# A change to a kernel

A Trainium2 kernel in raw Bass. Each change is traced through the code before it is run; then its result is given, and at the end why.

## The inputs

From the reference program:

~~~python
kernel_name = 'mk_macaron_d1_jaxref_r4_90f700'
~~~

The reference program's inputs, by name, type and shape:

~~~text
L0_attn_hidden: float32 [4, 1024, 256]
L0_attn_norm1_w: float32 [256]
L0_attn_norm2_w: float32 [256]
L0_attn_g_wq: float32 [256, 256]
L0_attn_g_kv_down: float32 [256, 64]
L0_attn_g_k_up: float32 [64, 64]
L0_attn_g_v_up: float32 [64, 64]
L0_attn_g_wo: float32 [256, 256]
L0_attn_l_wq: float32 [256, 256]
L0_attn_l_wk: float32 [256, 64]
L0_attn_l_wv: float32 [256, 64]
L0_attn_l_wo: float32 [256, 256]
L0_ffn_sim_matrix: float32 [256, 8]
L0_ffn_gates: float32 [8]
L0_ffn_q_proj: float32 [8, 256, 128]
L0_ffn_k_proj: float32 [8, 256, 128]
L0_ffn_v_proj: float32 [8, 256, 128]
L0_ffn_o_proj: float32 [8, 128, 256]
~~~

## The kernel

This version passes the check below. Parts that the changes do not touch are left out, as marked.

~~~python
import concourse.bass as bass
from concourse import mybir
from contextlib import ExitStack
P = 128
B, S, C = 4, 1024, 256
TILES = S // P
CT = C // P
HALF = 512
E, D = 8, 128
H, KVH, HD = 16, 4, 16
LAT = 64
WIN = 64
QK = (H + KVH) * HD
QKV = QK + KVH * HD
GW = LAT + H * HD
LW = QKV
AW = GW + LW + 2 * C
SPAN = P + WIN
XM = 4
PR = 6
LAG = 2
MASKED = -30000.0
K_ID, K_NEG, K_WIN, K_TRI8, K_COS = 0, 128, 256, 256 + SPAN, 256 + SPAN + 64
K_TRI = K_COS + 4 * 64
K_ALL = K_TRI + 128
F32, F16, F32R, I32 = mybir.dt.float32, mybir.dt.float16, mybir.dt.float32r, mybir.dt.int32
ALU, ACT, AX = mybir.AluOpType, mybir.ActivationFunctionType, mybir.AxisListType
class Mem:
    def __init__(self, nc, ctx):
        def sb(name, shape, dt=F32):
            return ctx.enter_context(nc.sbuf_tensor(name, shape, dt))
        self.const = sb("const", [P, K_ALL])
        self.ident16 = sb("ident16", [P, P], F16)
        self.zeros16 = sb("zeros16", [P, P], F16)
        self.win16 = sb("win16", [P, 2, SPAN], F16)
        self.tri16 = sb("tri16", [P, P], F16)
# ... lines 37 to 39 left out
        self.o_lo = sb("o_lo", [P, E * C], F32R)
        self.a_hi = sb("a_hi", [P, CT, AW], F32R)
        self.a_lo = sb("a_lo", [P, CT, AW], F32R)
        self.kv_up = sb("kv_up", [LAT, 2 * KVH * HD])
        self.sn_hi = sb("sn_hi", [P, CT, E], F32R)
        self.sn_lo = sb("sn_lo", [P, CT, E], F32R)
        self.sig = sb("sig", [P, E])
        self.norm_w = sb("norm_w", [P, 2, CT])
        self.xa = sb("xa", [P, TILES, C])
# ... lines 49 to 61 stand in the diff
        assert (word + words) * 4 <= self.arena_bytes, (name, word + words)
        self.views += 1
        return self.nc.alloc_sbuf_tensor_at(f"{name}_{self.views}", [P, n], dt, offset=self.base + 4 * word, align_bytes=4)[:]
    def carve(self, *parts):
        word, views = 0, {}
        for name, n, dt in parts:
            views[name] = self.at(name, word, n, dt)
            word += n // 2 if dt == F16 else n
        return views
class Chain:
    def __init__(self, eng, sem):
        self.eng, self.sem, self.n = eng, sem, 0
    def done(self, ins):
        self.n += 1
        ins.then_inc(self.sem, 1)
    def wait(self):
        self.eng.wait_ge(self.sem, self.n)
    def link(self, ins):
        self.done(ins)
        self.wait()
def semaphores(nc, ctx, stage, names):
    return {name: ctx.enter_context(nc.semaphore(f"{stage}_{name}")) for name in names.split()}
def rsqrt(nc, chain, out, t, x):
    chain.link(nc.vector.tensor_scalar(t.bitcast(I32), x.bitcast(I32), 1, None, ALU.logical_shift_right))
    chain.link(nc.vector.tensor_scalar(out.bitcast(I32), t.bitcast(I32), -1.0, float(0x5F3759DF), ALU.mult, ALU.add))
    for _ in range(3):
        chain.link(nc.vector.scalar_tensor_tensor(t, out, -0.5, out, ALU.mult, ALU.mult))
        chain.link(nc.vector.tensor_tensor(t, t, x, ALU.mult))
        last = nc.vector.scalar_tensor_tensor(out, t, 1.5, out, ALU.add, ALU.mult)
        chain.link(last)
SETUP_SEMS = "const w oo aw misc cast stage hi chain pchain pre sq exp"
def setup(nc, m, q, ins):
# ... lines 94 to 101 left out
    with nc.Block() as block:
        @block.sync
        def _(sp):
            sp.dma_start(m.const[:], ins["const"]).then_inc(q["const"], 16)
            sp.dma_start(sim, ins["L0_ffn_sim_matrix"].rearrange("(t p) e -> p t e", p=P)).then_inc(q["misc"], 16)
# ... lines 107 to 110 left out
            sp.dma_start(gt, ins["L0_ffn_gates"].partition_broadcast(P)).then_inc(q["misc"], 16)
            for i, n in enumerate(("q", "k", "v")):
                sp.dma_start(wst[:, i], ins[f"L0_ffn_{n}_proj"].rearrange("e (t p) d -> p (e t) d", p=P)).then_inc(q["w"], 16)
            sp.dma_start(v["ost"].rearrange("p (e c) -> p e c", e=E),
                         ins["L0_ffn_o_proj"].rearrange("e d c -> d e c")).then_inc(q["oo"], 16)
# ... lines 116 to 128 left out
        def _(act):
# ... lines 130 to 137 left out
            nc.scalar.activation(gt, gt, ACT.Exp, scale=-1.0).then_inc(q["exp"], 1)
            act.wait_ge(q["w"], 48)
            nc.scalar.copy(m.w_hi[:], wst).then_inc(q["hi"], 1)
            act.wait_ge(q["oo"], 16)
            nc.scalar.copy(m.o_hi[:], v["ost"]).then_inc(q["hi"], 1)
            act.wait_ge(q["cast"], 4)
            nc.scalar.copy(m.a_hi[:], ast).then_inc(q["hi"], 1)
        @block.vector
        def _(dve):
            chain = Chain(dve, q["chain"])
            dve.wait_ge(q["misc"], 64)
            nc.vector.tensor_tensor(sq, sim, sim, ALU.mult).then_inc(q["sq"], 1)
            dve.wait_ge(q["const"], 16)
# ... lines 151 to 161 left out
            for t in range(CT):
                for i, (a, n) in enumerate(((0, GW), (GW, LW))):
                    nc.vector.tensor_scalar(ast[:, t, a:a + n], ast[:, t, a:a + n], m.norm_w[:, i, t:t + 1], None,
                                            ALU.mult).then_inc(q["cast"], 1)
# ... lines 166 to 168 left out
            dve.wait_ge(q["hi"], 1)
            nc.vector.tensor_tensor(m.w_lo[:], wst, m.w_hi[:].bitcast(F32), ALU.subtract)
            dve.wait_ge(q["hi"], 2)
            nc.vector.tensor_tensor(m.o_lo[:], v["ost"], m.o_hi[:].bitcast(F32), ALU.subtract)
            dve.wait_ge(q["hi"], 3)
# ... lines 174 to 181 left out
def layernorm(nc, m, dve, chain, x, out, ready, done):
    var, rstd, t_ = (m.small[:, i, :] for i in (0, 1, 4))
    for h in range(2):
        ready(h)
        r = slice(4 * h, 4 * h + 4)
        for t in range(4 * h, 4 * h + 4):
            chain.done(nc.vector.bn_stats(m.stats[:, t, :], x[:, t, :]))
        chain.wait()
        for t in range(4 * h, 4 * h + 4):
            chain.done(nc.vector.bn_aggr(m.mv[:, t, :], m.stats[:, t, :]))
        chain.wait()
        chain.link(nc.vector.tensor_scalar(var[:, r], m.mv[:, r, 1], 1e-5, None, ALU.add))
        rsqrt(nc, chain, rstd[:, r], t_[:, r], var[:, r])
# ... lines 195 to 200 stand in the diff
                                  m.const[:, K_ID:K_ID + P])
    return ins
def three_pass(nc, out, w_hi, w_lo, x_hi, x_lo, first, last):
    nc.tensor.matmul(out, w_hi, x_hi, start=first, stop=False)
    nc.tensor.matmul(out, w_lo, x_hi, start=False, stop=False)
    return nc.tensor.matmul(out, w_hi, x_lo, start=False, stop=last)
def ffn(nc, m, q, b, x_dram, out_dram, first):
    x, out = (m.xa, m.xb) if first else (m.xb, m.xa)
    v = m.carve(("xmh", XM * CT * HALF, F32R), ("xml", XM * CT * HALF, F32R), ("qt", S, F32), ("kt", S, F32),
# ... lines 210 to 222 left out
    qt, kt, vt, at_hi, at_lo, cnt, rsum, nmax, rinv = (v[n] for n in
        ("qt", "kt", "vt", "at_hi", "at_lo", "cnt", "rsum", "nmax", "rinv"))
    ps = m.ps
    var, rstd, ss, rn = (m.small[:, i, :] for i in range(4))
    XB = [0, 1]
    LG = 2
    MB = [2, 3]
    QB = [4, 5, 6]
    VB = [0, 3]
    EARLY = 2
    AB = [7, 4]
# ... lines 234 to 238 left out
    before = [sum(len(chunks(j)) for j in range(i)) for i in range(TILES + 1)]
    def scores_of(i):
        bank = score_bank(i)
        return (ps[:, bank:bank + 2, :] if i >= 4 else ps[:, bank:bank + 1, :]).rearrange("p b n -> p (b n)")
    early = {0: "v0", 1: "s0 s1", 2: "t0 s2", 3: "t1 s3", 4: "t2", 5: "t3 a0", 6: "o0", 7: "o1"}
# ... lines 244 to 248 left out
    with nc.Block() as block:
        @block.sync
        def _(sp):
            if first:
                for h, s in enumerate((q["x0"], q["x1"])):
                    sp.dma_start(x[:, 4 * h:4 * h + 4, :],
                                 x_dram[bass.ds(b, 1), h * HALF:(h + 1) * HALF, :].rearrange("b (t p) c -> p (b t) c", p=P)).then_inc(s, 16)
# ... lines 256 to 377 left out
            def exponentials(i):
                act.wait_ge(q["nm"], i + 1)
                if i >= 2:
                    act.wait_ge(q["ptc"], before[i - 1])
                nc.scalar.activation(pp[:, i % 2, 0:(i + 1) * P], scores_of(i)[:, 0:(i + 1) * P], ACT.Exp, bias=nmax[:, i:i + 1],
                                     accum_out=rsum[:, i:i + 1]).then_inc(q["exp"], 1)
# ... lines 384 to 393 left out
        def _(pe):
# ... lines 395 to 426 left out
            def values(h):
                pe.wait_ge(q["ev"], 3 * h + 3)
                for t in range(4):
                    last = nc.tensor.transpose(ps[:, VB[h], t * P:(t + 1) * P], vt[:, t * P:(t + 1) * P], m.const[:, K_ID:K_ID + P])
                last.then_inc(q["vt"], 1)
            def scores(i):
                pe.wait_ge(q["ev"], 6 if i >= 4 else 3)
                if i == 5:
                    pe.wait_ge(q["atl"], 1)
                if i >= 2:
                    pe.wait_ge(q["exp"], i - 1)
                n = (i + 1) * P
                for a in range(0, n, HALF):
                    z = min(n, a + HALF)
                    last = nc.tensor.matmul(ps[:, score_bank(i) + a // HALF, 0:z - a], qt[:, i * P:(i + 1) * P], kt[:, a:z],
                                            start=True, stop=True)
                last.then_inc(q["s"], 1)
            def turn_probs(j):
# ... lines 445 to 449 left out
                for c, (k0, k1) in enumerate(chunks(j)):
# ... lines 451 to 453 left out
                    for k in range(k0, k1):
                        last = nc.tensor.transpose(ps[:, probs_bank(n), (k - k0) * P:(k - k0 + 1) * P],
                                                   pp[:, j % 2, k * P:(k + 1) * P], m.const[:, K_ID:K_ID + P])
                    last.then_inc(q["ptc"], 1)
            def attend(h):
# ... lines 459 to 461 left out
                keys = 4 * h + 4
                for k in range(keys):
                    q0 = max(0, k - 4 * h) * P
                    last = nc.tensor.matmul(ps[:, AB[h], q0:HALF], vv[:, k, :], pt[h][:, k, q0:HALF], start=k == 0, stop=k == keys - 1)
                last.then_inc(q["pv"], 1)
            def outputs(j):
                pe.wait_ge(q["atl"], j // 4 + 1)
                if j == EARLY:
                    pe.wait_ge(q["v"], 2)
                for ep in range(4):
                    z = 4 * j + ep
                    if z >= 2:
                        pe.wait_ge(q["z"], 2 * (z - 1))
                    r, c = slice(j * P, (j + 1) * P), slice(2 * ep * C, (2 * ep + 2) * C)
                    three_pass(nc, ps[:, out_bank(z), :], at_hi[:, r], at_lo[:, r], m.o_hi[:, c], m.o_lo[:, c], True, True).then_inc(q["zz"], 1)
            work = {"v": values, "s": scores, "t": turn_probs, "a": attend, "o": outputs}
            pe.wait_ge(q["m"], 1)
            mask_rows(0)
            for n in range(2 * E):
                if n + 1 < 2 * E:
                    mask_rows(n + 1)
                project(n)
# ... lines 484 to 841 stand in the diff
        m = Mem(nc, ctx)
        qs = semaphores(nc, ctx, "setup", SETUP_SEMS)
        qf, qa = semaphores(nc, ctx, "ffn", FFN_SEMS), semaphores(nc, ctx, "att", ATT_SEMS)
        x = ins["L0_attn_hidden"]
        setup(nc, m, qs, ins)
        with nc.Fori(0, B) as b:
            ffn(nc, m, qf, b, x, out, True)
            clear(nc, qf)
# ... lines 850 to 874 left out
def kernel(**inputs):
# ... lines 876 to 879 left out
    arrays, ins = {}, {}
    for name in _INS:
        a = np.ascontiguousarray(inputs[name])
        arrays[f"in_{name}"] = a
        ins[name] = nc.dram_tensor(f"in_{name}", a.shape, mybir.dt.from_np(a.dtype), kind="ExternalInput").ap()
    arrays["in_const"] = constants()
    ins["const"] = nc.dram_tensor("in_const", (P, K_ALL), F32, kind="ExternalInput").ap()
# ... lines 887 to 890 left out
~~~

## The check

Each version is built for the chip and then run in the instruction-level simulator with its race detector on. The run must end, and the outputs must be finite and agree with the reference within bounds. A version can fail by a data race, a semaphore race, a deadlock, NaN or inf, wrong values, a read of memory that it has not written, or a refusal by the build. The simulator fills memory that was never written with NaN and refuses most reads of bytes that still belong to an earlier tile. The race detector takes semaphore waits and drains, with what follows from them, as order. Queue order serves between TensorE's matmuls and transposes, except in the row-tile case below; on another engine it does not order a compute instruction's write after an earlier compute instruction's read, whatever the distance. It also counts as data races, when nothing orders them, two engines on one PSUM bank and 32-partition quadrant, reads included; two matmuls from different row tiles of one tiling mode into one bank and quadrant; and two Pool instructions in which different Q7 cores both read or both write the same 16 partitions, the cores being counted from each operand's start partition. A wait on an engine's compute instruction covers its earlier compute instructions. Most reads of SBUF or PSUM bytes last written under another tensor's name are refused, padding included.

## Change 1, to the kernel above

~~~diff
--- before.py
+++ after.py
@@ -49,13 +49,16 @@
         self.xb = sb("xb", [P, TILES, C])
         self.xn = sb("xn", [P, TILES, C])
         self.xt_hi = sb("xt_hi", [P, CT, S], F32R)
+        lo_base = nc.sbuf_base
         self.xt_lo = sb("xt_lo", [P, CT, S], F32R)
         self.stats = sb("stats", [P, TILES, 6])
         self.mv = sb("mv", [P, TILES, 2])
         self.small = sb("small", [P, 8, TILES])
+        self.rc = sb("rc", [P, 16])
         self.arena_bytes = 78 * 1024
         self.nc, self.base, self.views = nc, nc.sbuf_base, 0
         sb("arena", [P, self.arena_bytes // 4])
+        self.at_xt_lo = nc.alloc_sbuf_tensor_at("at_xt_lo", [P, CT, S], F32, offset=lo_base, align_bytes=4)
         self.ps = ctx.enter_context(nc.psum_tensor("ps", [P, 8, HALF], F32))
     def at(self, name, word, n, dt=F32):
         words = n // 2 if dt == F16 else n
@@ -195,6 +198,10 @@
         for t in range(4 * h, 4 * h + 4):
             done(nc.vector.tensor_scalar(out[:, t, :], x[:, t, :], m.mv[:, t, 0:1], rstd[:, t:t + 1],
                                          ALU.subtract, ALU.mult))
+def normed_mean_square(nc, m, chain, out):
+    rstd = m.small[:, 1, :]
+    chain.link(nc.vector.tensor_tensor(out, m.mv[:, :, 1], rstd, ALU.mult))
+    chain.link(nc.vector.tensor_tensor(out, out, rstd, ALU.mult))
 def transpose_rows(nc, m, pe, src, h, ct, bank):
     for t in range(4):
         ins = nc.tensor.transpose(m.ps[:, bank, t * P:t * P + P], src[:, 4 * h + t, ct * P:ct * P + P],
@@ -484,358 +491,385 @@
                 if n >= E:
                     run(work, early[n - E])
             run(work, late)
-ATT_SEMS = ("chain pchain achain u ss xn tr hi lo lat pj qkv sqd rsq rsp qn hlh hl va kz qtr qt kt s e "
+ATT_SEMS = ("chain pchain u ss rs tr hi lo lat latc pj qkv sqd rsq rsp qn hlh hl va qkt qkc s e "
             "at att an tr2 hi2 lo2 o r used")
 def attention(nc, m, q, local):
-    v = m.carve(("qkv", TILES * QKV, F32), ("t", 4 * QK, F32), ("rot", TILES * QK, F32),
-                ("qe", 4 * H * 4 * HD, F16), ("ke", 4 * KVH * 8 * HD, F16), ("qt", TILES * S, F16), ("kz", KVH * 2 * S, F16),
-                ("va", TILES * KVH * 32, F32), ("sums", 4 * (H + KVH), F32), ("guess", 4 * (H + KVH), F32), ("norms", 4 * (H + KVH), F32))
+    HS = H + KVH
+    HP = TILES // 2
+    v = m.carve(("qkv", TILES * QKV, F32), ("rot", TILES * QK, F32), ("t", HP * QK, F32), ("qe", HP * H * 4 * HD, F16),
+                ("ke", HP * KVH * 8 * HD, F16), ("qt", TILES * S, F16), ("kt", KVH * S, F16), ("va", TILES * KVH * 32, F32),
+                ("sums", HP * HS, F32), ("guess", HP * HS, F32), ("norms", HP * HS, F32), ("early", 2 * HP * QK, F32))
     U = m.xa
     qkv = v["qkv"].rearrange("p (t n) -> p t n", t=TILES)
     rot = v["rot"].rearrange("p (t n) -> p t n", t=TILES)
-    qn = v["t"][:, 0:4 * H * HD].rearrange("p (n d) -> p n d", d=HD)
-    kn = v["t"][:, 4 * H * HD:].rearrange("p (n d) -> p n d", d=HD)
+    qn = v["t"][:, 0:HP * H * HD].rearrange("p (n d) -> p n d", d=HD)
+    kn = v["t"][:, HP * H * HD:].rearrange("p (n d) -> p n d", d=HD)
     qe = v["qe"].rearrange("p (n s d) -> p n s d", s=4, d=HD)
     ke = v["ke"].rearrange("p (n z s d) -> p n z s d", z=2, s=4, d=HD)
     qt = v["qt"].rearrange("p (r n) -> p r n", r=H // 2)
-    kz = v["kz"].rearrange("p (g s n) -> p g s n", g=KVH, s=2)
+    kt = v["kt"].rearrange("p (g n) -> p g n", g=KVH)
     va = v["va"].rearrange("p (t g d) -> p t g d", t=TILES, g=KVH)
-    pr = m.at("pr", 0, PR * 2 * HALF).rearrange("p (r j n) -> p r j n", r=PR, j=2)
-    at = m.at("at", TILES * QKV + 4 * QK + TILES * QK, 2 * HALF).rearrange("p (r n) -> p r n", r=2)
-    rc = m.at("rc", PR * 2 * HALF, 16).rearrange("p (t h) -> p t h", t=4)
-    lat_t = m.at("lat", TILES * QKV + 4 * QK, S)[0:LAT, :]
-    var, rstd, ss, rs = (m.small[:, i, :] for i in range(4))
+    place = [("early", 0), ("early", 1), ("qkv", 0), ("qkv", 1), ("qkv", 2), ("rot", 0)]
+    pr = [v[name][:, i * 2 * HALF:(i + 1) * 2 * HALF].rearrange("p (j n) -> p j n", j=2) for name, i in place]
+    rot_t = v["early"][:, 0:HP * QK]
+    qt_word = TILES * QKV + TILES * QK + HP * QK + HP * H * 2 * HD + HP * KVH * 4 * HD
+    squares = [v["early"][:, HP * QK:2 * HP * QK], m.at("sq1", qt_word, HP * QK)]
+    lat_t = m.at("lat", qt_word + HP * QK, S)[0:LAT, :]
+    row_junk = m.at("junk", qt_word, TILES * C).rearrange("p (t c) -> p t c", t=TILES)
+    at = [m.at_xt_lo[:, i, HALF:] for i in range(2)]
+    ms, ss, rs, guess8 = (m.small[:, i, :] for i in (6, 2, 3, 4))
+    rc = m.rc[:].rearrange("p (t h) -> p t h", t=4)
     ps, ps16 = m.ps, m.ps[:].bitcast(F16)
     cos = m.const[:, K_COS + 128 * local:K_COS + 128 * local + 64].rearrange("p (t f) -> p t f", t=TILES)
     sin = m.const[:, K_COS + 128 * local + 64:K_COS + 128 * local + 128].rearrange("p (t f) -> p t f", t=TILES)
-    HS = H + KVH
     def rotary(h):
-        r, shape = slice(4 * h, 4 * h + 4), [P, 4, HS, HD // 2]
+        r, shape = slice(HP * h, HP * h + HP), [P, HP, HS, HD // 2]
         pair = qkv[:, r, 0:QK].rearrange("p t (h f z) -> p t h f z", h=HS, z=2)
         to = rot[:, r, :].rearrange("p t (h f z) -> p t h f z", h=HS, z=2)
         cb, sb_ = (x[:, r, :].unsqueeze(2).to_broadcast(shape) for x in (cos, sin))
         return pair[:, :, :, :, 0], pair[:, :, :, :, 1], to, cb, sb_
     wo = GW + LW + (C if local else 0)
-    XB, JB, LB = [0, 1], [2, 3], [4, 5]
-    TB, KB = [4, 5], [6, 7]
+    XB, JB, LB = [0, 1, 6, 7], [2, 3], [4, 5]
+    QKB = [6, 4, 5, 7, 0, 1] + 6 * [7]
+    PIECES = [("k", 0), ("q", 0), ("q", 1), ("k", 2), ("q", 2), ("q", 3), ("k", 4), ("k", 6), ("q", 4), ("q", 5), ("q", 6), ("q", 7)]
     SB, VB, AB = [0, 2], [4, 5], 6
-    OB = [0, 1]
-    steps = []
-    for g in range(KVH):
-        if local:
-            for k in range(TILES):
-                steps.append((g, 0, k, None, k * P, min(SPAN, S - k * P), True))
-        else:
-            for h in range(2):
-                for k in range(4 * h + 4):
-                    for a in range(2):
-                        q0 = max(k * P, h * HALF)
-                        steps.append((g, h, k, a, q0, (h + 1) * HALF - q0, k >= 4 * h))
-    unit_end = {}
-    for n, (g, h, k, a, q0, w, diag) in enumerate(steps):
-        if local and k == 3:
-            unit_end[2 * g] = n + 1
-        if k == (TILES - 1 if local else 4 * h + 3):
-            unit_end[2 * g + (1 if local else h)] = n + 1
+    OB = [7, 7, 0, 1]
+    steps, unit_end = [], []
     per = 1 if local else 2
+    for h in range(2):
+        for g in range(KVH):
+            for k in range(4 * h + 4):
+                a0, a1 = max(k * P, h * HALF), (h + 1) * HALF
+                if local:
+                    a1 = min(a1, k * P + SPAN)
+                for a in range(per):
+                    if a1 > a0:
+                        steps.append((g, h, k, a, a0, a1 - a0, a0 - k * P))
+            unit_end.append(len(steps))
+    plan, pending = [], []
+    side = [("q", j) for j in range(6, 12)]
+    start = 5 if not local else 6
+    for i, n in enumerate(range(0, len(steps) + LAG * per, per)):
+        if unit_end[3] <= n < unit_end[3] + per:
+            plan += side
+            side = []
+        if n < len(steps):
+            plan.append(("s", n))
+        if n >= LAG * per:
+            done = n - LAG * per + per
+            plan.append(("p", done - per))
+            plan += [("t", u) for u in pending]
+            if pending == [3]:
+                side = [("x", 0), ("x", 1), ("o", 0), ("o", 1)]
+            pending = [u for u, end in enumerate(unit_end) if end == done]
+            plan += [("u", u) for u in pending]
+        if i >= start and side:
+            plan.append(side.pop(0))
+    plan += [("t", u) for u in pending] + side
+    def follow(work):
+        for kind, i in plan:
+            if kind in work:
+                work[kind](i)
     with nc.Block() as block:
         @block.gpsimd
         def _(pool):
             chain = Chain(pool, q["pchain"])
-            nc.gpsimd.memset(kz[64:128, :, 0, :], 0.0).then_inc(q["kz"], 1)
-            pool.wait_ge(q["kz"], 1)
-            nc.gpsimd.memset(kz[0:64, :, 1, :], 0.0).then_inc(q["kz"], 1)
-            pool.wait_ge(q["kz"], 2)
             chain.link(nc.gpsimd.memset(va, 0.0))
             chain.link(nc.gpsimd.memset(va[:, :, :, HD:HD + 1], 1.0))
             for h in range(2):
-                r = slice(4 * h, 4 * h + 4)
-                pool.wait_ge(q["qkv"], 4 * h + 4)
+                r = slice(HP * h, HP * h + HP)
+                pool.wait_ge(q["qkv"], HP * h + HP)
                 even, odd, to, cb, sb_ = rotary(h)
-                p1, p2 = (m.xn[:, i, :].rearrange("p t c -> p (t c)")[:, 0:2 * QK].rearrange("p (t h f) -> p t h f", t=4, h=HS)
+                p1, p2 = (m.xn[:, i, :].rearrange("p t c -> p (t c)")[:, 0:HP * QK // 2].rearrange("p (t h f) -> p t h f", t=HP, h=HS)
                           for i in (slice(0, 4), slice(4, 8)))
                 if h:
                     pool.wait_ge(q["rsp"], h)
-                elif not local:
-                    pool.wait_ge(q["pj"], TILES)
                 chain.done(nc.gpsimd.tensor_tensor(p1, even, sb_, ALU.mult))
                 chain.link(nc.gpsimd.tensor_tensor(p2, odd, cb, ALU.mult))
                 nc.gpsimd.tensor_tensor(to[:, :, :, :, 1], p1, p2, ALU.add).then_inc(q["rsp"], 1)
                 nc.gpsimd.tensor_copy(va[:, r, :, 0:HD], qkv[:, r, QK:].rearrange("p t (g d) -> p t g d", d=HD)).then_inc(q["va"], 1)
+            pool.wait_ge(q["qn"], 4)
+            pool.wait_ge(q["qkt"], 6)
+            for z in range(2):
+                nc.gpsimd.tensor_copy(ke[:, :, z, 0:2, :], kn.unsqueeze(2).to_broadcast([P, HP * KVH, 2, HD])).then_inc(q["hlh"], 1)
+            nc.gpsimd.tensor_copy(qe[:, :, 0::2, :], qn.unsqueeze(2).to_broadcast([P, HP * H, 2, HD])).then_inc(q["hlh"], 1)
+            if local:
+                for j in range(TILES // 2):
+                    pool.wait_ge(q["r"], j + 1)
+                    both = slice(2 * j, 2 * j + 2)
+                    nc.gpsimd.tensor_tensor(m.xb[:, both, :], m.xb[:, both, :], U[:, both, :], ALU.add)
         @block.vector
         def _(dve):
             chain = Chain(dve, q["chain"])
-            if not local:
+            if local:
+                dve.wait_ge(q["ss"], TILES)
+                chain.link(nc.vector.tensor_scalar(ms, ss, 1.0 / C, 1e-6, ALU.mult, ALU.add))
+            else:
                 layernorm(nc, m, dve, chain, m.xb, U, lambda h: None, lambda ins: ins.then_inc(q["u"], 1))
-            dve.wait_ge(q["ss"], TILES)
-            chain.link(nc.vector.tensor_scalar(ss, ss, 1.0 / C, 1e-6, ALU.mult, ALU.add))
-            rsqrt(nc, chain, rs, m.small[:, 4, :], ss)
-            for t in range(TILES):
-                nc.vector.tensor_scalar(m.xn[:, t, :], U[:, t, :], rs[:, t:t + 1], None, ALU.mult).then_inc(q["xn"], 1)
+                normed_mean_square(nc, m, chain, ms)
+                chain.link(nc.vector.tensor_scalar(ms, ms, 1e-6, None, ALU.add))
+            rsqrt(nc, chain, rs, guess8, ms)
+            dve.sem_inc(q["rs"], 1)
             for n in range(4):
                 h, ct = divmod(n, 2)
                 r = slice(h * HALF, (h + 1) * HALF)
                 dve.wait_ge(q["hi"], n + 1)
-                nc.vector.tensor_tensor(m.xt_lo[:, ct, r], ps[:, XB[ct], :], m.xt_hi[:, ct, r].bitcast(F32),
+                nc.vector.tensor_tensor(m.xt_lo[:, ct, r], ps[:, XB[n], :], m.xt_hi[:, ct, r].bitcast(F32),
                                         ALU.subtract).then_inc(q["lo"], 1)
             def rope(h):
-                r = slice(4 * h, 4 * h + 4)
                 even, odd, to, cb, sb_ = rotary(h)
-                t1 = v["t"][:, 0:2 * QK].rearrange("p (t h f) -> p t h f", t=4, h=HS)
-                t2 = v["t"][:, 2 * QK:].rearrange("p (t h f) -> p t h f", t=4, h=HS)
-                dve.wait_ge(q["qkv"], 4 * h + 4)
-                if h == 0 and not local:
-                    dve.wait_ge(q["pj"], TILES)
-                if h == 1:
-                    dve.wait_ge(q["hl"], 3)
+                t1, t2 = (rot_t[:, i * HP * QK // 2:(i + 1) * HP * QK // 2].rearrange("p (t h f) -> p t h f", t=HP, h=HS) for i in range(2))
+                dve.wait_ge(q["qkv"], HP * h + HP)
+                if h:
+                    dve.wait_ge(q["rsq"], h)
                 chain.done(nc.vector.tensor_tensor(t1, even, cb, ALU.mult))
                 chain.link(nc.vector.tensor_tensor(t2, odd, sb_, ALU.mult))
                 nc.vector.tensor_tensor(to[:, :, :, :, 0], t1, t2, ALU.subtract).then_inc(q["rsq"], 1)
+            sums, guess, norms = (v[n_] for n_ in ("sums", "guess", "norms"))
+            def head_sums(h):
                 dve.wait_ge(q["sqd"], h + 1)
-                sums, guess, norms = (v[n_] for n_ in ("sums", "guess", "norms"))
-                chain.link(nc.vector.tensor_reduce(sums, v["t"].rearrange("p (n d) -> p n d", d=HD), AX.X, ALU.add))
+                chain.link(nc.vector.tensor_reduce(sums, squares[h].rearrange("p (n d) -> p n d", d=HD), AX.X, ALU.add))
+            def head_norms(h):
                 chain.link(nc.vector.tensor_scalar(sums, sums, 1.0 / HD, 1e-6, ALU.mult, ALU.add))
                 rsqrt(nc, chain, norms, guess, sums)
-                nv = norms.rearrange("p (t h) -> p t h", t=4)
-                for o, h0, hn in ((qn, 0, H), (kn, H, KVH)):
-                    nc.vector.tensor_tensor(o.rearrange("p (t h) d -> p t h d", t=4),
-                                            rot[:, r, h0 * HD:(h0 + hn) * HD].rearrange("p t (h d) -> p t h d", d=HD),
-                                            nv[:, :, h0:h0 + hn].unsqueeze(3).to_broadcast([P, 4, hn, HD]), ALU.mult).then_inc(q["qn"], 1)
+                dve.wait_ge(q["rsq"], h + 1)
+                dve.wait_ge(q["rsp"], h + 1)
+                nv = norms.rearrange("p (t h) -> p t h", t=HP)
+                for o, h0, hn in ((kn, H, KVH), (qn, 0, H)):
+                    nc.vector.tensor_tensor(o.rearrange("p (t h) d -> p t h d", t=HP),
+                                            rot[:, HP * h:HP * h + HP, h0 * HD:(h0 + hn) * HD].rearrange("p t (h d) -> p t h d", d=HD),
+                                            nv[:, :, h0:h0 + hn].unsqueeze(3).to_broadcast([P, HP, hn, HD]), ALU.mult).then_inc(q["qn"], 1)
             def low_parts(h):
-                dve.wait_ge(q["hlh"], 3 * (h + 1))
-                nc.vector.tensor_tensor(qe[:, :, 1::2, :], qn.unsqueeze(2).to_broadcast([P, 4 * H, 2, HD]), qe[:, :, 0::2, :],
+                dve.wait_ge(q["hlh"], 3 * h + 2)
+                for z in range(2):
+                    nc.vector.tensor_tensor(ke[:, :, z, 2:4, :], kn.unsqueeze(2).to_broadcast([P, HP * KVH, 2, HD]),
+                                            ke[:, :, z, 0:2, :], ALU.subtract).then_inc(q["hl"], 1)
+                dve.wait_ge(q["hlh"], 3 * h + 3)
+                nc.vector.tensor_tensor(qe[:, :, 1::2, :], qn.unsqueeze(2).to_broadcast([P, HP * H, 2, HD]), qe[:, :, 0::2, :],
                                         ALU.subtract).then_inc(q["hl"], 1)
-                for z in range(2):
-                    nc.vector.tensor_tensor(ke[:, :, z, 2:4, :], kn.unsqueeze(2).to_broadcast([P, 4 * KVH, 2, HD]),
-                                            ke[:, :, z, 0:2, :], ALU.subtract).then_inc(q["hl"], 1)
-            def take_q(h):
-                for t in range(4 * h, 4 * h + 4):
-                    dve.wait_ge(q["qtr"], t + 1)
-                    nc.vector.tensor_copy(qt[:, :, t * P:(t + 1) * P],
-                                          ps16[:, TB[t % 2], :].rearrange("p (r n) -> p r n", n=P)).then_inc(q["qt"], 1)
+            def take_piece(j):
+                kind, t = PIECES[j]
+                dve.wait_ge(q["qkt"], j + 1)
+                if kind == "q":
+                    ins = nc.vector.tensor_copy(qt[:, :, t * P:(t + 1) * P], ps16[:, QKB[j], :].rearrange("p (r n) -> p r n", n=P))
+                else:
+                    ins = nc.vector.tensor_copy(kt[:, :, t * P:(t + 2) * P].rearrange("p g (t n) -> p t g n", t=2),
+                                                ps16[:, QKB[j], :].rearrange("p (t g n) -> p t g n", t=2, n=P))
+                ins.then_inc(q["qkc"], 1)
             rope(0)
+            head_sums(0)
+            head_norms(0)
+            rope(1)
+            head_sums(1)
             low_parts(0)
-            rope(1)
-            take_q(0)
+            for j in (1, 2, 4, 5):
+                take_piece(j)
+            head_norms(1)
             low_parts(1)
-            take_q(1)
-            def unit_out(n):
-                g, h = divmod(n, 2)
-                dve.wait_ge(q["used"], unit_end[n])
-                nc.vector.tensor_copy(at[:, n % 2], ps[:, VB[n % 2], :]).then_inc(q["at"], 1)
-            def unit_norm(n):
-                g, h = divmod(n, 2)
-                dve.wait_ge(q["att"], n + 1)
+            def unit_out(u):
+                dve.wait_ge(q["used"], unit_end[u])
+                if u >= 2:
+                    dve.wait_ge(q["att"], u - 1)
+                nc.vector.tensor_copy(at[u % 2], ps[:, VB[u % 2], :]).then_inc(q["at"], 1)
+            def unit_norm(u):
+                h, g = divmod(u, KVH)
+                dve.wait_ge(q["att"], u + 1)
                 a = ps[:, AB, :].rearrange("p (t h d) -> p t h d", t=4, h=4)
                 chain.link(nc.vector.reciprocal(rc, a[:, :, :, HD]))
                 nc.vector.tensor_tensor(m.xn[:, 4 * h:4 * h + 4, g * 64:(g + 1) * 64].rearrange("p t (h d) -> p t h d", d=HD),
                                         a[:, :, :, 0:HD], rc.unsqueeze(3).to_broadcast([P, 4, 4, HD]), ALU.mult).then_inc(q["an"], 1)
-            for u in range(2 * KVH):
-                if u >= 1:
-                    unit_norm(u - 1)
-                unit_out(u)
-            unit_norm(2 * KVH - 1)
-            for n in range(4):
-                h, ct = divmod(n, 2)
-                r = slice(h * HALF, (h + 1) * HALF)
+            def take_rows(n):
+                dve.wait_ge(q["tr2"], n + 1)
+                r = slice(0, HALF)
+                nc.vector.tensor_copy(m.xt_hi[:, n, r], ps[:, OB[0], :]).then_inc(q["hi2"], 1)
                 dve.wait_ge(q["hi2"], n + 1)
-                nc.vector.tensor_tensor(m.xt_lo[:, ct, r], ps[:, 6 + ct, :], m.xt_hi[:, ct, r].bitcast(F32),
+                nc.vector.tensor_tensor(m.xt_lo[:, n, r], ps[:, OB[0], :], m.xt_hi[:, n, r].bitcast(F32), ALU.subtract).then_inc(q["lo2"], 1)
+            def add_outputs(j):
+                dve.wait_ge(q["o"], j + 1)
+                both = slice(2 * j, 2 * j + 2)
+                nc.vector.tensor_tensor(U[:, both, :], U[:, both, :], ps[:, OB[j], :].rearrange("p (t c) -> p t c", t=2),
+                                        ALU.add).then_inc(q["r"], 1)
+            follow({"u": unit_out, "t": unit_norm, "q": take_piece, "x": take_rows, "o": add_outputs})
+            for ct in range(2):
+                dve.wait_ge(q["hi2"], ct + 3)
+                nc.vector.tensor_tensor(m.xt_lo[:, ct, HALF:], ps[:, VB[ct], :], m.xt_hi[:, ct, HALF:].bitcast(F32),
                                         ALU.subtract).then_inc(q["lo2"], 1)
-            for t in range(TILES):
-                dve.wait_ge(q["o"], t + 1)
-                add = nc.vector.tensor_tensor(U[:, t, :], U[:, t, :], ps[:, OB[t % 2], 0:C], ALU.add)
-                add.then_inc(q["r"], 1)
-                if local:
-                    dve.wait_ge(q["r"], t + 1)
-                    nc.vector.tensor_tensor(m.xb[:, t, :], m.xb[:, t, :], U[:, t, :], ALU.add)
+            for j in (2, 3):
+                add_outputs(j)
         @block.scalar
         def _(act):
-            for t in range(TILES):
-                if not local:
-                    act.wait_ge(q["u"], t + 1)
-                if t:
-                    act.wait_ge(q["ss"], t)
-                nc.scalar.activation(v["t"][:, 0:C], U[:, t, :], ACT.Square, accum_out=ss[:, t:t + 1]).then_inc(q["ss"], 1)
-            for n in range(4):
+            def take_row_half(n):
                 h, ct = divmod(n, 2)
                 act.wait_ge(q["tr"], n + 1)
-                nc.scalar.copy(m.xt_hi[:, ct, h * HALF:(h + 1) * HALF], ps[:, XB[ct], :]).then_inc(q["hi"], 1)
-            if not local:
-                for h in range(2):
+                nc.scalar.copy(m.xt_hi[:, ct, h * HALF:(h + 1) * HALF], ps[:, XB[n], :]).then_inc(q["hi"], 1)
+            if local:
+                for t in range(TILES):
+                    nc.scalar.activation(row_junk[:, t, :], U[:, t, :], ACT.Square, accum_out=ss[:, t:t + 1]).then_inc(q["ss"], 1)
+                    if t % 4 == 3:
+                        take_row_half(t // 4)
+                for n in range(2, 4):
+                    take_row_half(n)
+            else:
+                for n in range(4):
+                    take_row_half(n)
+            act.wait_ge(q["rs"], 1)
+            for h in range(2):
+                if not local:
                     act.wait_ge(q["lat"], h + 1)
-                    nc.scalar.copy(lat_t[:, h * HALF:(h + 1) * HALF], ps[0:LAT, LB[h], :]).then_inc(q["achain"], 1)
-            for t in range(TILES):
-                act.wait_ge(q["pj"], t + 1)
-                nc.scalar.copy(qkv[:, t, :], ps[:, JB[t % 2], 0:QKV]).then_inc(q["qkv"], 1)
-            def squares(h):
-                act.wait_ge(q["rsq"], h + 1)
-                act.wait_ge(q["rsp"], h + 1)
-                nc.scalar.activation(v["t"].rearrange("p (t n) -> p t n", t=4), rot[:, 4 * h:4 * h + 4, :], ACT.Square).then_inc(q["sqd"], 1)
-            def high_parts(h):
-                act.wait_ge(q["qn"], 2 * (h + 1))
-                if h:
-                    act.wait_ge(q["qtr"], 4)
-                nc.scalar.copy(qe[:, :, 0::2, :], qn.unsqueeze(2).to_broadcast([P, 4 * H, 2, HD])).then_inc(q["hlh"], 1)
-                for z in range(2):
-                    nc.scalar.copy(ke[:, :, z, 0:2, :], kn.unsqueeze(2).to_broadcast([P, 4 * KVH, 2, HD])).then_inc(q["hlh"], 1)
-            def take_k(h):
-                for t in range(4 * h, 4 * h + 4):
-                    act.wait_ge(q["qtr"], t + 1)
-                    kp = ps16[:, KB[t % 2], 0:HALF].rearrange("p (g n) -> p g n", n=P)
-                    for s in range(2):
-                        half = slice(64 * s, 64 * s + 64)
-                        nc.scalar.copy(kz[half, :, s, t * P:(t + 1) * P], kp[half]).then_inc(q["kt"], 1)
-            squares(0)
-            high_parts(0)
-            squares(1)
-            act.wait_ge(q["kz"], 2)
-            take_k(0)
-            high_parts(1)
-            take_k(1)
-            for n, (g, h, k, a, q0, w, diag) in enumerate(steps):
-                act.wait_ge(q["s"], n + 1)
-                if n >= PR:
-                    act.wait_ge(q["used"], n - PR + 1)
-                if n == 0:
-                    act.wait_ge(q["hl"], 6)
-                    act.wait_ge(q["va"], 2)
-                w_ = 2 * w if local else w
-                nc.scalar.activation(pr[:, n % PR, :, 0:w_], ps[:, SB[n % 2]:SB[n % 2] + 2, 0:w_], ACT.Exp,
-                                     scale=float(HD) ** -0.5).then_inc(q["e"], 1)
-            for n in range(4):
-                h, ct = divmod(n, 2)
-                act.wait_ge(q["tr2"], n + 1)
-                nc.scalar.copy(m.xt_hi[:, ct, h * HALF:(h + 1) * HALF], ps[:, 6 + ct, :]).then_inc(q["hi2"], 1)
+                    nc.scalar.copy(lat_t[:, h * HALF:(h + 1) * HALF], ps[0:LAT, LB[h], :]).then_inc(q["latc"], 1)
+                for t in range(HP * h, HP * h + HP):
+                    act.wait_ge(q["pj"], t + 1)
+                    nc.scalar.activation(qkv[:, t, :], ps[:, JB[t % 2], 0:QKV], ACT.Copy, scale=rs[:, t:t + 1]).then_inc(q["qkv"], 1)
+                act.wait_ge(q["qkv"], HP * h + HP)
+                nc.scalar.activation(squares[h].rearrange("p (t n) -> p t n", t=HP), qkv[:, HP * h:HP * h + HP, 0:QK],
+                                     ACT.Square).then_inc(q["sqd"], 1)
+            act.wait_ge(q["qn"], 1)
+            for z in range(2):
+                nc.scalar.copy(ke[:, :, z, 0:2, :], kn.unsqueeze(2).to_broadcast([P, HP * KVH, 2, HD])).then_inc(q["hlh"], 1)
+            act.wait_ge(q["qn"], 2)
+            nc.scalar.copy(qe[:, :, 0::2, :], qn.unsqueeze(2).to_broadcast([P, HP * H, 2, HD])).then_inc(q["hlh"], 1)
+            for j in (0, 3):
+                t = PIECES[j][1]
+                act.wait_ge(q["qkt"], j + 1)
+                nc.scalar.copy(kt[:, :, t * P:(t + 2) * P].rearrange("p g (t n) -> p t g n", t=2),
+                               ps16[:, QKB[j], :].rearrange("p (t g n) -> p t g n", t=2, n=P)).then_inc(q["qkc"], 1)
+            act.wait_ge(q["va"], 2)
+            def exponentials(n0):
+                for n in range(n0, min(n0 + per, len(steps))):
+                    w = steps[n][5]
+                    act.wait_ge(q["s"], n + 1)
+                    if n >= PR:
+                        act.wait_ge(q["used"], n - PR + 1)
+                    w_ = 2 * w if local else w
+                    nc.scalar.activation(pr[n % PR][:, :, 0:w_], ps[:, SB[n % 2]:SB[n % 2] + 2, 0:w_], ACT.Exp,
+                                         scale=float(HD) ** -0.5).then_inc(q["e"], 1)
+            follow({"s": exponentials})
+            for ct in range(2):
+                act.wait_ge(q["tr2"], ct + 3)
+                nc.scalar.copy(m.xt_hi[:, ct, HALF:], ps[:, VB[ct], :]).then_inc(q["hi2"], 1)
         @block.tensor
         def _(pe):
             for n in range(4):
                 h, ct = divmod(n, 2)
-                pe.wait_ge(q["xn"], 4 * h + 4)
-                if n >= 2:
-                    pe.wait_ge(q["lo"], n - 1)
-                transpose_rows(nc, m, pe, m.xn, h, ct, XB[ct]).then_inc(q["tr"], 1)
-            pe.wait_ge(q["lo"], 4)
-            if not local:
-                for h in range(2):
+                if not local:
+                    pe.wait_ge(q["u"], 4 * h + 4)
+                transpose_rows(nc, m, pe, U, h, ct, XB[n]).then_inc(q["tr"], 1)
+            for h in range(2):
+                pe.wait_ge(q["lo"], 2 * h + 2)
+                if not local:
                     r = slice(h * HALF, (h + 1) * HALF)
                     for ct in range(CT):
                         last = three_pass(nc, ps[:, LB[h], :], m.a_hi[:, ct, 0:P], m.a_lo[:, ct, 0:P], m.xt_hi[:, ct, r],
                                           m.xt_lo[:, ct, r], ct == 0, ct == CT - 1)
                     last.then_inc(q["lat"], 1)
-            for t in range(TILES):
-                r = slice(t * P, (t + 1) * P)
-                if t >= 2:
-                    pe.wait_ge(q["qkv"], t - 1)
-                c0, n = (GW, QKV) if local else (LAT, H * HD)
-                for ct in range(CT):
-                    last = three_pass(nc, ps[:, JB[t % 2], 0:n], m.xt_hi[:, ct, r], m.xt_lo[:, ct, r],
-                                      m.a_hi[:, ct, c0:c0 + n], m.a_lo[:, ct, c0:c0 + n], ct == 0, ct == CT - 1)
-                if not local:
-                    pe.wait_ge(q["achain"], t // 4 + 1)
-                    last = nc.tensor.matmul(ps[:, JB[t % 2], n:QKV], lat_t[:, r], m.kv_up[:], start=True, stop=True)
-                last.then_inc(q["pj"], 1)
-            for t in range(TILES):
-                pe.wait_ge(q["hl"], 3 * (t // 4 + 1))
-                if t >= 2:
-                    pe.wait_ge(q["qt"], t - 1)
-                    pe.wait_ge(q["kt"], 2 * (t - 1))
-                for j in range(H // 2):
-                    src = qe[:, (t % 4) * H + 2 * j:(t % 4) * H + 2 * j + 2].rearrange("p h s d -> p (h s d)")
-                    nc.tensor.transpose(ps16[:, TB[t % 2], j * P:(j + 1) * P], src, m.ident16[:])
-                for g in range(KVH):
-                    src = ke[:, (t % 4) * KVH + g].rearrange("p z s d -> p (z s d)")
-                    last = nc.tensor.transpose(ps16[:, KB[t % 2], g * P:(g + 1) * P], src, m.ident16[:])
-                last.then_inc(q["qtr"], 1)
-            pe.wait_ge(q["qt"], TILES)
-            pe.wait_ge(q["kt"], 2 * TILES)
-            pe.wait_ge(q["va"], 2)
-            def scores(n):
-                g, h, k, a, q0, w, diag = steps[n]
-                if n >= 2:
-                    pe.wait_ge(q["e"], n - 1)
-                keys, banks = slice(k * P, (k + 1) * P), (SB[n % 2], SB[n % 2] + 1)
-                for i in range(2):
+                for t in range(4 * h, 4 * h + 4):
+                    r = slice(t * P, (t + 1) * P)
+                    if t >= 2:
+                        pe.wait_ge(q["qkv"], t - 1)
+                    c0, n = (GW, QKV) if local else (LAT, H * HD)
+                    for ct in range(CT):
+                        last = three_pass(nc, ps[:, JB[t % 2], 0:n], m.xt_hi[:, ct, r], m.xt_lo[:, ct, r],
+                                          m.a_hi[:, ct, c0:c0 + n], m.a_lo[:, ct, c0:c0 + n], ct == 0, ct == CT - 1)
+                    if not local:
+                        pe.wait_ge(q["latc"], h + 1)
+                        last = nc.tensor.matmul(ps[:, JB[t % 2], n:QKV], lat_t[:, r], m.kv_up[:], start=True, stop=True)
+                    last.then_inc(q["pj"], 1)
+            def turn_piece(j):
+                kind, t = PIECES[j]
+                pe.wait_ge(q["hl"], 3 * (t // HP) + (2 if kind == "k" else 3))
+                if j >= 6:
+                    pe.wait_ge(q["qkc"], j)
+                if kind == "q":
+                    for i in range(H // 2):
+                        n = (t % HP) * H + 2 * i
+                        src = qe[:, n:n + 2].rearrange("p h s d -> p (h s d)")
+                        last = nc.tensor.transpose(ps16[:, QKB[j], i * P:(i + 1) * P], src, m.ident16[:])
+                else:
+                    for i in range(2 * KVH):
+                        src = ke[:, (t % HP) * KVH + i].rearrange("p z s d -> p (z s d)")
+                        last = nc.tensor.transpose(ps16[:, QKB[j], i * P:(i + 1) * P], src, m.ident16[:])
+                last.then_inc(q["qkt"], 1)
+            for j in range(6):
+                turn_piece(j)
+            pe.wait_ge(q["va"], 1)
+            def scores(n0):
+                g, h, k, a, q0, w, d = steps[n0]
+                pe.wait_ge(q["qkc"], 6 * (h + 1))
+                keys = slice(k * P, (k + 1) * P)
+                for n in range(n0, n0 + per):
+                    a = n - n0
+                    if n >= 2:
+                        pe.wait_ge(q["e"], n - 1)
+                    banks = (SB[n % 2], SB[n % 2] + 1)
+                    for i in range(2):
+                        rows = slice(64 * i, 64 * i + 64)
+                        if local:
+                            nc.tensor.matmul(ps[:, banks[i], 0:2 * w], m.ident16[:], m.win16[:, :, d:d + w], start=True, stop=False)
+                            for j in range(2):
+                                last = nc.tensor.matmul(ps[:, banks[i], j * w:(j + 1) * w], kt[rows, g, keys],
+                                                        qt[rows, 2 * g + j, q0:q0 + w], start=False, stop=j == 1)
+                        else:
+                            c = 0
+                            if d == 0:
+                                c = P
+                                nc.tensor.matmul(ps[:, banks[i], 0:P], m.ident16[:], m.tri16[:], start=True, stop=False)
+                                last = nc.tensor.matmul(ps[:, banks[i], 0:P], kt[rows, g, keys], qt[rows, 2 * g + a, q0:q0 + P],
+                                                        start=False, stop=True)
+                            if c < w:
+                                last = nc.tensor.matmul(ps[:, banks[i], c:w], kt[rows, g, keys], qt[rows, 2 * g + a, q0 + c:q0 + w],
+                                                        start=True, stop=True)
+                    last.then_inc(q["s"], 1)
+            def products(n0):
+                g, h, k, a, q0, w, d = steps[n0]
+                u = h * KVH + g
+                first = n0 == (unit_end[u - 1] if u else 0)
+                if first and h and g == 0:
+                    pe.wait_ge(q["va"], 2)
+                if first and u >= 2:
+                    pe.wait_ge(q["at"], u - 1)
+                if first and local:
+                    nc.tensor.matmul(ps[:, VB[u % 2], :], m.zeros16[:], m.zeros16[:].unsqueeze(1).to_broadcast([P, 4, P]),
+                                     start=True, stop=True)
+                pe.wait_ge(q["e"], n0 + per)
+                for hd in range(4):
+                    pair, i = divmod(hd, 2)
+                    o = ps[32 * hd:32 * hd + 32, VB[u % 2], q0 - h * HALF:q0 - h * HALF + w]
                     if local:
-                        nc.tensor.matmul(ps[:, banks[i], 0:2 * w], m.ident16[:], m.win16[:, :, 0:w], start=True, stop=False)
-                        for j in range(2):
-                            last = nc.tensor.matmul(ps[:, banks[i], j * w:(j + 1) * w], kz[:, g, j, keys],
-                                                    qt[:, 2 * g + i, q0:q0 + w], start=False, stop=j == 1)
+                        last = nc.tensor.matmul(o, va[:, k, g, :], pr[n0 % PR][:, i, pair * w:(pair + 1) * w],
+                                                start=False, stop=True, skip_group_check=True)
                     else:
-                        c = 0
-                        if diag:
-                            c = P
-                            nc.tensor.matmul(ps[:, banks[i], 0:P], m.ident16[:], m.tri16[:], start=True, stop=False)
-                            last = nc.tensor.matmul(ps[:, banks[i], 0:P], kz[:, g, i, keys], qt[:, 2 * g + a, q0:q0 + P],
-                                                    start=False, stop=True)
-                        if c < w:
-                            last = nc.tensor.matmul(ps[:, banks[i], c:w], kz[:, g, i, keys], qt[:, 2 * g + a, q0 + c:q0 + w],
-                                                    start=True, stop=True)
-                last.then_inc(q["s"], 1)
-            def free_bank(u):
-                if u >= 2:
-                    pe.wait_ge(q["at"], u - 1)
-            def products(n0):
-                g, h, k, a, q0, w, diag = steps[n0]
-                n1 = n0 + per - 1
-                pe.wait_ge(q["e"], n1 + 1)
-                val = va[:, k, g, :]
-                if local:
-                    if k == 0:
-                        for u in (2 * g, 2 * g + 1):
-                            free_bank(u)
-                            nc.tensor.matmul(ps[:, VB[u % 2], :], m.zeros16[:], m.zeros16[:].unsqueeze(1).to_broadcast([P, 4, P]),
-                                             start=True, stop=True)
-                    pieces = [(q0, min(q0 + w, HALF))] if q0 < HALF else [(q0, q0 + w)]
-                    if q0 < HALF < q0 + w:
-                        pieces.append((HALF, q0 + w))
-                    for a0, a1 in pieces:
-                        for hd in range(4):
-                            x = pr[:, n0 % PR, hd // 2, (hd % 2) * w + a0 - q0:(hd % 2) * w + a1 - q0]
-                            last = nc.tensor.matmul(ps[32 * hd:32 * hd + 32, VB[a0 // HALF], a0 % HALF:a0 % HALF + a1 - a0], val, x,
-                                                    start=False, stop=True, skip_group_check=True)
-                else:
-                    u = 2 * g + h
-                    if k == 0:
-                        free_bank(u)
-                    for hd in range(4):
-                        x = pr[:, (n0 + hd // 2) % PR, hd % 2, 0:w]
-                        last = nc.tensor.matmul(ps[32 * hd:32 * hd + 32, VB[u % 2], q0 - h * HALF:HALF], val, x,
-                                                start=k == 0, stop=k == 4 * h + 3)
-                return last
+                        last = nc.tensor.matmul(o, va[:, k, g, :], pr[(n0 + pair) % PR][:, i, 0:w], start=k == 0, stop=k == 4 * h + 3)
+                last.then_inc(q["used"], per)
             def turn(u):
                 pe.wait_ge(q["at"], u + 1)
                 if u:
                     pe.wait_ge(q["an"], u)
                 for t in range(4):
-                    last = nc.tensor.transpose(ps[:, AB, t * P:(t + 1) * P], at[:, u % 2, t * P:(t + 1) * P], m.const[:, K_ID:K_ID + P])
+                    last = nc.tensor.transpose(ps[:, AB, t * P:(t + 1) * P], at[u % 2][:, t * P:(t + 1) * P], m.const[:, K_ID:K_ID + P])
                 last.then_inc(q["att"], 1)
-            pending = []
-            for n in range(0, len(steps) + LAG * per, per):
-                for i in range(n, min(n + per, len(steps))):
-                    scores(i)
-                if n >= LAG * per:
-                    used = n - LAG * per + per
-                    products(used - per).then_inc(q["used"], per)
-                    while pending:
-                        turn(pending.pop(0))
-                    pending = [u for u, end in unit_end.items() if end == used]
-            while pending:
-                turn(pending.pop(0))
+            def turn_rows(ct):
+                pe.wait_ge(q["an"], KVH)
+                if ct:
+                    pe.wait_ge(q["lo2"], ct)
+                transpose_rows(nc, m, pe, m.xn, 0, ct, OB[0]).then_inc(q["tr2"], 1)
+            def outputs(j):
+                if j < 2:
+                    pe.wait_ge(q["lo2"], 2)
+                if j == 1:
+                    pe.wait_ge(q["r"], 1)
+                for t in (2 * j, 2 * j + 1):
+                    r = slice(t * P, (t + 1) * P)
+                    for ct in range(CT):
+                        last = three_pass(nc, ps[:, OB[j], (t % 2) * C:(t % 2 + 1) * C], m.xt_hi[:, ct, r], m.xt_lo[:, ct, r],
+                                          m.a_hi[:, ct, wo:wo + C], m.a_lo[:, ct, wo:wo + C], ct == 0, ct == CT - 1)
+                last.then_inc(q["o"], 1)
+            follow({"s": scores, "p": products, "t": turn, "q": turn_piece, "x": turn_rows, "o": outputs})
             pe.wait_ge(q["an"], 2 * KVH)
-            for n in range(4):
-                h, ct = divmod(n, 2)
-                if n >= 2:
-                    pe.wait_ge(q["lo2"], n - 1)
-                transpose_rows(nc, m, pe, m.xn, h, ct, 6 + ct).then_inc(q["tr2"], 1)
+            for ct in range(2):
+                transpose_rows(nc, m, pe, m.xn, 1, ct, VB[ct]).then_inc(q["tr2"], 1)
             pe.wait_ge(q["lo2"], 4)
-            for t in range(TILES):
-                r = slice(t * P, (t + 1) * P)
-                if t >= 2:
-                    pe.wait_ge(q["r"], t - 1)
-                for ct in range(CT):
-                    last = three_pass(nc, ps[:, OB[t % 2], 0:C], m.xt_hi[:, ct, r], m.xt_lo[:, ct, r],
-                                      m.a_hi[:, ct, wo:wo + C], m.a_lo[:, ct, wo:wo + C], ct == 0, ct == CT - 1)
-                last.then_inc(q["o"], 1)
+            for j in (2, 3):
+                outputs(j)
 def build(nc, ins, out):
     ctx = ExitStack()
     with ctx:
~~~

### Trace

1. Hunks.
- Mem: adds `rc` [P,16]. Adds `at_xt_lo`, an F32 tensor at `lo_base`, taken just before `xt_lo` is allocated.
- `normed_mean_square`: var·rstd² into `ms`.
- `ATT_SEMS`: adds rs, latc, qkt, qkc.
- carve: new order, `kt` replaces `kz`, adds `early`. `pr` becomes slices of early/qkv/rot. `sq1`, `lat` and `junk` alias `qt`. `at` = `at_xt_lo[:, i, HALF:]`.
- Banks: XB 0,1,6,7; QKB; OB 7,7,0,1. Steps are h-major, with a `plan`.
- Pool: takes the h=1 high parts and the local residual add.
- DVE, ACT, PE: `rs` is applied at the qkv copy, pieces are transposed, scores use 64-row operands, and output work moves into the plan.

2. Arena, in words: qkv 3072, rot 2560, t 1280, qe 2048, ke 1024, qt 4096, kt 2048, va 1024, 3×80 = 240, early 2560. The total is 19952 words = 79808 B against 79872 B, so it fits. `qt_word` = 3072+2560+1280+2048+1024 = 9984, the start of qt. sq1 covers 9984–11264, lat 11264–12288, junk 9984–12032, all inside qt.

3. Aliases on qt. Is anything read under a foreign name?
- junk is only written, each tile to its own row, and ACT later passes `wait_ge(q["tr"])` and `wait_ge(q["rs"], 1)`. `rs` follows the DVE wait on ss ≥ 8, so sq1 is written after junk.
- The first qt write is `take_piece(1)`. It follows `head_sums(1)`, which is chain-linked after sqd ≥ 2.
- sqd 2 follows qkv 8, which follows pj 8, the last read of lat.
- Each qt column block is written by its q piece before scores: qkc ≥ 6 for h=0 and ≥ 12 for h=1.
These close.

4. `at_xt_lo` against `xt_lo[:, :, HALF:]`.
- The first write, `unit_out(0)`, waits on used. That PE increment covers the earlier projection reads.
- `take_rows` and `outputs(0,1)` touch only columns below 512 (t ≤ 3).
- The final `xt_lo[:, ct, HALF:]` write waits hi2 ≥ 3, which follows tr2 3, which follows `turn(7)` on PE.
- Each name is rewritten before it is read.
No conflict here.

5. `rs` semaphore. `rsqrt` ends with `chain.link(last)`, so `dve.sem_inc(q["rs"], 1)` sits behind a wait on completion. ACT's read of `rs` is ordered.

6. Scaling.
- Global: lat is computed from unscaled U. k and v = lat·kv_up are linear in the printed lines, and the per-token `scale=rs` is applied on the whole qkv row, where tokens are partitions.
- Squares are taken before the rotation, which preserves each head's norm.
- mean(U²) = var·rstd², since U has zero mean.
Values agree so far.

7. Counters with two incrementing engines.
- hlh: ACT gives 1–3. Pool gives 4–6 after qn ≥ 4, and DVE reaches qn 4 only after `low_parts(0)` waited hlh ≥ 3. In `low_parts(1)`, hlh ≥ 5 means Pool's two ke copies.
- Pool overwrites ke/qe after qkt ≥ 6, and after qn 4 covers the reads of `low_parts(0)`.
- `head_norms(1)` overwrites kn/qn after the chain, and ACT's reads are covered by hlh ≥ 3.
- qkc: ACT gives j=0,3 and DVE gives j=1,2,4,5. PE's first wait is qkc ≥ 6, which needs all six. DVE's j ≥ 6 waits qkt ≥ 7, which follows that wait.
- hi2: DVE gives 1,2. ACT gives 3,4 after tr2 ≥ 3, behind an ≥ 8, after DVE's own waits.
Every wait value is unambiguous.

8. Banks of the first six pieces: 6,4,5,7,0,1.
- Banks 6,7,0,1 were read by ACT and DVE, and PE waited lo ≥ 4 at h=1.
- Banks 4,5 (LB) are covered by latc ≥ 2.
- Scores and `turn` reuse these banks after qkc ≥ 6.
- Scores on banks 2,3 (JB) follow hl ≥ 3, behind qn, rsq and qkv.
- Is qkv 8 covered? `rope(1)` waits for it before `low_parts(0)`, so hl covers it.

9. `pr` slots.
- early[0:2048] overlaps rot_t and squares[0]. ACT's exp(0) waits s ≥ 1, which needs qkc ≥ 6, including DVE piece 5. That covers `rope(1)` and `head_sums(0)`.
- qkv slots are covered by va ≥ 2, rsq and sqd.
- rot[0:1024] holds tiles 0–3, last read by `head_norms(0)`. `head_norms(1)` reads from word 1280 upward.
The slots are clear.

10. Plan.
- Global: units have 8 steps for h=0, so unit_end[3] = 32 at i=16. Side pieces run at i=5..10.
- Local: h=0 gives 4 steps per unit, so unit_end[3] = 16, with pieces at i=6..11. For h=1, k=3 gives a1 = 576 > 512, so there are 5 steps.
- Is the side list with x/o set in time? `pending == [3]` is met at n=36 (global) after ("t",3), and x0, x1, o0, o1 follow.
- Bank 7 is chained by qkc, lo2 and r.
- `turn_rows(0)` writes bank 7 after scores waited qkc ≥ 12.
- DVE order follows the same plan, and no cycle appears.

11. Scores with 64-row operands. `kt[rows, ...]` and `qt[rows, ...]` have K=64, at partition 0 for i=0 and partition 64 for i=1, so these are two row tiles. Within one step they write different banks: `banks[0]` and `banks[1]`. Across steps, bank SB[n%2]+i is always written by row tile i, with the wait e ≥ n−1.

12. Does a full-array matmul meet a row-tiled one in one bank? The `ident16`/`tri16` mask matmul (K=128) precedes the K=64 matmul in the same bank. The check names different row tiles of one tiling mode. These are different modes, and queue order between TensorE instructions serves. The global `start=True` for columns c:w clears bits only after the diagonal group has stopped, so the data stays.

13. Head mapping.
- qt rows 0–63 hold head 2r and rows 64–127 hold head 2r+1, with r = 2g+a. kt holds both z copies.
- Global: hd reads step n0+pair, bank i, which is head 4g+2·pair+i = 4g+hd.
- Local: bank i, column block j holds head 4g+2j+i, and products reads `[:, i, pair*w:]`. Again 4g+hd.
- Piece k at t: `ke[(t%4)*4+i]` for i < 8 is (tile, g), matching "p t g n".
- Window for h=1, k=3: q0=512, w=64, d=128, so `win16[..., 128:192]`, which lies inside SPAN. 2w ≤ 384.
- Global tri is applied at d == 0, which is k ≥ 4h.

14. Tail.
- `transpose_rows(m.xn, 1, ...)` writes VB after an ≥ 8, which covers `unit_out(6,7)`.
- ACT's write to `xt_hi[HALF:]` follows tr2.
- `outputs(2,3)` write banks 0 and 1. The last exponentials are covered by e ≥ len(steps) in products.
- `outputs(0)` runs two groups in bank 7 one after the other, on disjoint columns.
- `unit_norm` writes xn after Pool's p1/p2 use (rsp ≥ 2 in `head_norms(1)`).

15. Pool at h=0 now writes `m.xn` with only qkv ≥ 4, and xn is no longer read early in this block. lat now lies inside qt and no longer on rot, so the removed pj wait is not needed. The local Pool add waits r ≥ j+1, uses SBUF operands only, and all operands start at partition 0. `rope(1)` rewrites rot_t after rsq ≥ 1. `head_sums(1)` rewrites sums after the chain. `norms` is rewritten in `head_norms(1)` after waits that cover qn. `rc` is rewritten after att ≥ u+1, behind an ≥ u. The opening PE transpose of U in local mode has no wait and rests on the block boundary. The build lines around that boundary are left out.

16. Weighing. No fault follows from the printed lines. The riskiest new access is the row-tiled score matmul sharing banks with the mask matmul. It is closed by the different modes of step 12, by `banks[i]` being tied to `rows` for the two row tiles, and by `pe.wait_ge(q["e"], n - 1)` for ACT's reads. Next is the F32 alias over `xt_lo`, closed by the hi2 wait. The forecast is a pass.

Verdict before the run: it passes the check (chance of passing: 62 in 100).

### Result

The version passed the check.

## Why change 1 passed

A near version failed with a data race:

~~~text
PsumBankConflict: PSUM bank conflict (core 0): PE WRITE(ps) and the earlier DVE READ(ps) both use PSUM bank 7, partitions 0-31, and nothing orders them: the earlier instruction is DVE instruction #392 and engine PE is only synchronized with DVE instructions through #391.
Prior Instruction I-1798 : DVE TensorTensor wait:S[att_o]>=1 out=[dt.float32@xa_set:[[2048, 128], [1, 256]]] in=[dt.float32@xa_set:[[2048, 128], [1, 256]], dt.float32@ps_set+3584:[[4096, 128], [1, 256]]] op=AluOpType.add  update:S[att_r]++1
[cut]
~~~

From that version to this one (the hunks that bear on the fault; one other is left out):

~~~diff
--- before.py
+++ after.py
@@ -534,5 +534,5 @@
     PIECES = [("k", 0), ("q", 0), ("q", 1), ("k", 2), ("q", 2), ("q", 3), ("k", 4), ("k", 6), ("q", 4), ("q", 5), ("q", 6), ("q", 7)]
     SB, VB, AB = [0, 2], [4, 5], 6
-    OUT = 7
+    OB = [7, 7, 0, 1]
     steps, unit_end = [], []
     per = 1 if local else 2
@@ -561,5 +561,5 @@
             plan += [("t", u) for u in pending]
             if pending == [3]:
-                side = [("x", 0), ("x", 1)] + [("o", t) for t in range(4)]
+                side = [("x", 0), ("x", 1), ("o", 0), ("o", 1)]
             pending = [u for u, end in enumerate(unit_end) if end == done]
             plan += [("u", u) for u in pending]
@@ -681,18 +682,19 @@
                 dve.wait_ge(q["tr2"], n + 1)
                 r = slice(0, HALF)
-                nc.vector.tensor_copy(m.xt_hi[:, n, r], ps[:, OUT, :]).then_inc(q["hi2"], 1)
+                nc.vector.tensor_copy(m.xt_hi[:, n, r], ps[:, OB[0], :]).then_inc(q["hi2"], 1)
                 dve.wait_ge(q["hi2"], n + 1)
-                nc.vector.tensor_tensor(m.xt_lo[:, n, r], ps[:, OUT, :], m.xt_hi[:, n, r].bitcast(F32), ALU.subtract).then_inc(q["lo2"], 1)
-            def add_output(t):
-                dve.wait_ge(q["o"], t + 1)
-                o = ps[:, OUT, (t % 2) * C:(t % 2 + 1) * C] if t < 4 else ps[:, t % 2, 0:C]
-                nc.vector.tensor_tensor(U[:, t, :], U[:, t, :], o, ALU.add).then_inc(q["r"], 1)
-            follow({"u": unit_out, "t": unit_norm, "q": take_piece, "x": take_rows, "o": add_output})
+                nc.vector.tensor_tensor(m.xt_lo[:, n, r], ps[:, OB[0], :], m.xt_hi[:, n, r].bitcast(F32), ALU.subtract).then_inc(q["lo2"], 1)
+            def add_outputs(j):
+                dve.wait_ge(q["o"], j + 1)
+                both = slice(2 * j, 2 * j + 2)
+                nc.vector.tensor_tensor(U[:, both, :], U[:, both, :], ps[:, OB[j], :].rearrange("p (t c) -> p t c", t=2),
+                                        ALU.add).then_inc(q["r"], 1)
+            follow({"u": unit_out, "t": unit_norm, "q": take_piece, "x": take_rows, "o": add_outputs})
             for ct in range(2):
                 dve.wait_ge(q["hi2"], ct + 3)
                 nc.vector.tensor_tensor(m.xt_lo[:, ct, HALF:], ps[:, VB[ct], :], m.xt_hi[:, ct, HALF:].bitcast(F32),
                                         ALU.subtract).then_inc(q["lo2"], 1)
-            for t in range(4, TILES):
-                add_output(t)
+            for j in (2, 3):
+                add_outputs(j)
         @block.scalar
         def _(act):
@@ -850,23 +852,23 @@
                 if ct:
                     pe.wait_ge(q["lo2"], ct)
-                transpose_rows(nc, m, pe, m.xn, 0, ct, OUT).then_inc(q["tr2"], 1)
-            def output(t):
-                r = slice(t * P, (t + 1) * P)
-                if t == 0:
+                transpose_rows(nc, m, pe, m.xn, 0, ct, OB[0]).then_inc(q["tr2"], 1)
+            def outputs(j):
+                if j < 2:
                     pe.wait_ge(q["lo2"], 2)
-                if t in (2, 3) or t >= 6:
-                    pe.wait_ge(q["r"], t - 1)
-                o = ps[:, OUT, (t % 2) * C:(t % 2 + 1) * C] if t < 4 else ps[:, t % 2, 0:C]
-                for ct in range(CT):
-                    last = three_pass(nc, o, m.xt_hi[:, ct, r], m.xt_lo[:, ct, r],
-                                      m.a_hi[:, ct, wo:wo + C], m.a_lo[:, ct, wo:wo + C], ct == 0, ct == CT - 1)
+                if j == 1:
+                    pe.wait_ge(q["r"], 1)
+                for t in (2 * j, 2 * j + 1):
+                    r = slice(t * P, (t + 1) * P)
+                    for ct in range(CT):
+                        last = three_pass(nc, ps[:, OB[j], (t % 2) * C:(t % 2 + 1) * C], m.xt_hi[:, ct, r], m.xt_lo[:, ct, r],
+                                          m.a_hi[:, ct, wo:wo + C], m.a_lo[:, ct, wo:wo + C], ct == 0, ct == CT - 1)
                 last.then_inc(q["o"], 1)
-            follow({"s": scores, "p": products, "t": turn, "q": turn_piece, "x": turn_rows, "o": output})
+            follow({"s": scores, "p": products, "t": turn, "q": turn_piece, "x": turn_rows, "o": outputs})
             pe.wait_ge(q["an"], 2 * KVH)
             for ct in range(2):
                 transpose_rows(nc, m, pe, m.xn, 1, ct, VB[ct]).then_inc(q["tr2"], 1)
             pe.wait_ge(q["lo2"], 4)
-            for t in range(4, TILES):
-                output(t)
+            for j in (2, 3):
+                outputs(j)
 def build(nc, ins, out):
     ctx = ExitStack()
~~~

The tightest place was PSUM bank 7, where `outputs(j)` writes the output projection mid-plan while DVE drains it. With `OB = [7, 7, 0, 1]`, `outputs(j)` fills both 256-column halves, tiles `2 * j` and `2 * j + 1`, before its single `last.then_inc(q["o"], 1)`, and `add_outputs(j)` reads the bank after `dve.wait_ge(q["o"], j + 1)`. The refill is held by `if j == 1: pe.wait_ge(q["r"], 1)`. `outputs(2)` and `outputs(3)` write banks 0 and 1, apart from each other.

The near version incremented `o` per tile and made PE wait on `r` only `if t in (2, 3) or t >= 6`. DVE's add for tile 0 (`wait:S[att_o]>=1`, `ps_set+3584` = 7 × 512, 256 columns) read bank 7 with nothing ordering it against PE's next write there, by the printed waits `output(1)` into columns 256 to 511 (`output(2)` already waits `r` ≥ 1): PE was synchronized "through #391", the reader was #392. The rule stands in the check and in the Trainium skill, "PSUM — Partial Sum Buffer": two engines on one bank and quadrant collide even on disjoint columns, so guards go by bank. Message and page agree. Neither version was run on a chip.

The trace in hindsight. Steps 10 and 14 held the deciding place, briefly: bank 7 chained by qkc, lo2 and r, and the two groups of `outputs(0)` one after the other; neither step says that `o` rises once, after both groups. Step 16 ranked the row-tiled scores as riskiest; the near run broke at bank 7.

Step 7's "PE's first wait is qkc ≥ 6" is true: `turn_piece` waits on `qkc` only from j = 6, and `scores(0)`, first in the plan, waits `6 * (h + 1)` = 6. Step 3's "`rs` follows the DVE wait on ss ≥ 8" is true only locally: the global branch neither waits on `ss` nor writes junk, so the alias is safe there too.

Step 15 rested on left-out block-boundary lines; the pass settles that for the simulator only.

To carry over. When a change packs several matmul outputs into one PSUM bank, check that the count the reader waits for is reached only after every write into that bank ahead of the read, and that the next write waits on the reader; disjoint columns of one bank and quadrant give no protection.
